# A change to a kernel

A Trainium2 kernel in raw Bass. Each change is traced through the code before it is run; then its result is given, and at the end why.

## The inputs

From the reference program:

~~~python
kernel_name = 'mk_gps_d2_gnn_r32_a1d1ba'
~~~

The reference program's inputs, by name, type and shape:

~~~text
x: float32 [3125, 256]
src: int32 [50000]
dst: int32 [50000]
edge_attr_3: float32 [50000, 3]
L0_gnn_W: float32 [256, 256]
L0_gnn_a_src: float32 [8, 32]
L0_gnn_a_dst: float32 [8, 32]
L0_gnn_edge_W: float32 [256, 3]
L0_gnn_edge_b: float32 [256]
L0_gnn_bias: float32 [256]
L0_mix_wq: float32 [256, 256]
L0_mix_wk: float32 [256, 256]
L0_mix_wv: float32 [256, 256]
L0_mix_wo: float32 [256, 256]
L0_mix_bo: float32 [256]
L0_mix_ln_k_g: float32 [64]
L0_mix_ln_k_b: float32 [64]
L0_mix_ln_v_g: float32 [64]
L0_mix_ln_v_b: float32 [64]
L0_ffn_gate_w: float32 [256, 8]
L0_ffn_gate_b: float32 [8]
L0_ffn_w1: float32 [8, 256, 1024]
L0_ffn_b1: float32 [8, 1024]
L0_ffn_w2: float32 [8, 1024, 256]
L0_ffn_b2: float32 [8, 256]
L1_gnn_W1: float32 [256, 512]
L1_gnn_att_src1: float32 [4, 128]
L1_gnn_att_dst1: float32 [4, 128]
L1_gnn_b1: float32 [512]
L1_gnn_W2: float32 [512, 256]
L1_gnn_att_src2: float32 [1, 256]
L1_gnn_att_dst2: float32 [1, 256]
L1_gnn_b2: float32 [256]
L1_mix_W_qkv: float32 [256, 384]
L1_mix_W_out: float32 [128, 256]
L1_mix_b_out: float32 [256]
L1_ffn_router_w: float32 [32, 256]
L1_ffn_router_b: float32 [32]
L1_ffn_W1: float32 [32, 256, 64]
L1_ffn_b1: float32 [32, 64]
L1_ffn_W2: float32 [32, 64, 256]
L1_ffn_b2: float32 [32, 256]
~~~

## The kernel

This version passes the check below. Parts that the changes do not touch are left out, as marked.

~~~python
from contextlib import ExitStack
import concourse.bass as bass
from concourse import mybir
F32 = mybir.dt.float32
BF16 = mybir.dt.bfloat16
I32 = mybir.dt.int32
FP8 = mybir.dt.float8e4
ALU = mybir.AluOpType
ACT = mybir.ActivationFunctionType
AX = mybir.AxisListType.X
P = 128
N = 3125
D = 256
E = 50000
NT = -(-N // P)
NLAST = N - (NT - 1) * P
NPAD = NT * P
U = 5
EB = 256
NB = -(-E // EB)
W = NB + NT - 1
SUB = EB // P
WS = W * SUB
WC = 2
WP = W // WC
BIG = 2.0 ** 100
NEG_SLOPE = 0.2
LN_EPS = 1e-5
H0, DH0 = 8, 32
MH, MD = 4, 64
E0, F0 = 8, 1024
CAP = -(-5 * N // (4 * E0))
H1, DH1 = 4, 128
E1, F1 = 32, 64
LH, LD = 4, 32
T1 = (NPAD - E1) // P + E1
ENC_ROWS = 3 * (3 * 3 + 1)
# ... lines 38 to 47 stand in the diff
BANKS = 8
EARLY0 = 30
HELD_AT = 5120
NBP = NB // 2
SRC_AT = WSP * (2 * H1 + 1) - NB * SUB
TERMS_AT = NT * 3 * (D + H0) // 2
PEN_AT = {H0: 9900, H1: 10300, 1: 3100}
class Program:
    def __init__(self, nc, stack):
        self.nc, self.stack, self.used = nc, stack, []
    def sbuf(self, name, shape, dt=F32):
        return self.stack.enter_context(self.nc.sbuf_tensor(name, shape, dt))
    def dram(self, name, shape, dt=F32):
        return self.nc.dram_tensor(name, shape, dt, kind="Internal").ap()
class Stage:
    def __init__(self, prog, name):
        self.prog, self.nc, self.name = prog, prog.nc, name
        self.stack = ExitStack()
        self.sems = []
        self.stale = prog.used
    def sem(self, name):
        s = self.nc.alloc_semaphore(f"{self.name}_{name}")
        self.sems.append(s)
        return s
    def sem_sw(self, name):
        return self.nc.alloc_semaphore(f"{self.name}_{name}")
    def sbuf(self, name, shape, dt=F32):
        return self.stack.enter_context(self.nc.sbuf_tensor(f"{self.name}_{name}", shape, dt))
    def psum(self, name, shape, dt=F32):
        return self.stack.enter_context(self.nc.psum_tensor(f"{self.name}_{name}", shape, dt))
    def block(self):
        return self.stack.enter_context(self.nc.Block())
    def clear_stale(self, pool):
        numbers = sorted(s.num for s in self.stale)
        first = 0
        for n in range(1, len(numbers) + 1):
            if n == len(numbers) or numbers[n] != numbers[n - 1] + 1:
                pool.sem_clear(range(numbers[first], numbers[n - 1] + 1))
                first = n
    def __enter__(self):
        return self
    def __exit__(self, *exc):
        self.stack.__exit__(*exc)
        for s in self.stale:
            self.nc.release_semaphore(s)
        self.prog.used = self.sems
        return False
def split3(step, out, value, rest):
    dve = step.engine
    step(dve.tensor_copy(out[0], value))
    step(dve.tensor_tensor(rest[0], value, out[0], ALU.subtract))
    step(dve.tensor_copy(out[1], rest[0]))
    step(dve.tensor_tensor(rest[1], rest[0], out[1], ALU.subtract))
    step(dve.tensor_copy(out[2], rest[1]))
def aligned(engine, first, last):
    return engine.bass.Fori(first, last, engines=[engine.engine], head_slot={engine.engine: 0})
def load_four(engine, values, low, high):
    return engine.bass.values_load_multi_w_load_instructions(values, engines=(engine.engine,), min_val=low, max_val=high)[1]
class Steps:
    def __init__(self, engine, sem):
        self.engine, self.sem, self.n = engine, sem, 0
    def __call__(self, ins):
        self.n += 1
        ins.then_inc(self.sem, 1)
        self.engine.wait_ge(self.sem, self.n)
def load_rows(sp, sem, dst, rows):
    return sp.dma_start(dst, rows.partition_broadcast(P).rearrange("p a d -> p (a d)")).then_inc(sem, 16)
def norm_tiles(st):
    T = {"stats": st.sbuf("ln_stats", [P, NT, 6])}
    for n in ("total", "gap", "within", "mean", "gap2", "within2", "var", "std", "rstd", "shift"):
        T[n] = st.sbuf("ln_" + n, [P, NT])
    return T
def chunk_moments(dve, step, K, T, c, s_var):
    part = slice(c * U, (c + 1) * U)
    stats = T["stats"]
    for t in range(c * U, (c + 1) * U):
        ins = dve.bn_stats(stats[:, t, :], K.x[:, t, :])
    step(ins)
    dve.tensor_tensor(T["total"][:, part], stats[:, part, 1], stats[:, part, 4], ALU.add)
    dve.tensor_tensor(T["gap"][:, part], stats[:, part, 1], stats[:, part, 4], ALU.subtract)
# ... lines 128 to 144 left out
def items_project_l0(prog, K, A):
    with Stage(prog, "items") as st:
# ... lines 147 to 150 left out
        R = DH0 + 1
# ... lines 152 to 218 left out
        s_rows = st.sem("rows")
# ... lines 220 to 233 left out
        def _(sp):
# ... lines 235 to 252 left out
            sp.dma_start(key_prev[:, :, :], key_flat[0:WS * P].rearrange("(c p e) -> p c e", c=WC, p=WP)).then_inc(s_rows, 16)
            sp.dma_start(key_next[:, :, :], key_flat[2:2 + WS * P].rearrange("(c p e) -> p c e", c=WC, p=WP)).then_inc(s_rows, 16)
# ... lines 255 to 327 left out
        def _(dve):
# ... lines 329 to 395 left out
            dve.wait_ge(s_rows, 32)
# ... lines 397 to 460 left out
        after = K.xn[:, 2:4, :].rearrange("p t d -> p (t d)")[:, 0:L].bitcast(I32)
# ... lines 462 to 617 left out
def linear_attention_l0(prog, K, A):
    with Stage(prog, "mix0") as st:
        GS, QR = 2 * SUB, 3
# ... lines 621 to 639 left out
        R = ENC_ROWS
# ... lines 641 to 655 left out
        s_gath, gathered = K.gath, list(K.gathered)
# ... lines 657 to 665 left out
        def _(sp):
# ... lines 667 to 678 left out
            for g in range(EARLY0):
                q = g % QR
                sp.wait_ge(s_gath[q], gathered[q] + 16 * GS * (g // QR + 1))
# ... lines 682 to 688 left out
        def _(pool):
            st.clear_stale(pool)
            for g in range(EARLY0):
# ... lines 692 to 694 left out
                for k in range(GS):
                    pool.indirect_dma_start(rows[:, q, k, :], None, K.table0[:, :],
                                            bass.IndirectOffsetOnAxis(ap=K.src_blk[:, g * GS + k:g * GS + k + 1], axis=0)).then_inc(s_gath[q], 16)
# ... lines 698 to 829 left out
        for q in range(QR):
            K.gathered[q] += 16 * GS * len(range(q, EARLY0, QR))
def edge_scores_l0(prog, K, A):
    H, C = H0, C0
    with Stage(prog, "score0") as st:
        G, Q, U2, QR = 2, 5, 2, 6
        GS = G * SUB
        R = ENC_ROWS
# ... lines 838 to 841 left out
        enc = flat[:, WS * H:WS * H + U2 * SUB * ROW0].rearrange("p (u n) -> p u n", u=U2)
        U3 = 3
        prod = flat[:, WS * H + U2 * SUB * ROW0:WS * H + (U2 + U3) * SUB * ROW0].rearrange("p (u n) -> p u n", u=U3)
# ... lines 845 to 848 left out
        ps_en = st.psum("ps_en", [P, U2, 512])
        ps_hd = st.psum("ps_hd", [P, U2, SUB, 512])
        s_load = [st.sem(f"load{q}") for q in range(Q)]
        s_gath, gathered = K.gath, list(K.gathered)
# ... lines 853 to 873 left out
        def _(sp):
# ... lines 875 to 883 left out
            def keep(n):
                g, q = EARLY0 + n, n % QR
                sp.wait_ge(s_gath[q], gathered[q] + 16 * GS * (n // QR + 1))
# ... lines 887 to 903 left out
        def _(pool):
            st.clear_stale(pool)
            for n in range(late):
# ... lines 907 to 910 left out
                for k in range(GS):
                    pool.indirect_dma_start(rows[:, q, k, :], None, K.table0[:, :],
                                            bass.IndirectOffsetOnAxis(ap=K.src_blk[:, g * GS + k:g * GS + k + 1], axis=0)).then_inc(s_gath[q], 16)
# ... lines 914 to 935 left out
        def _(act):
# ... lines 937 to 942 left out
            def sources(n):
                g, q = EARLY0 + n, n % QR
                act.wait_ge(s_gath[q], gathered[q] + 16 * GS * (n // QR + 1))
# ... lines 946 to 970 left out
        def _(dve):
# ... lines 972 to 983 left out
            def total(w):
                dve.wait_ge(s_prod, w + 1 + U2)
                dve.tensor_reduce(al[:, w * SUB:(w + 1) * SUB, :], prod[:, w % U3, :].rearrange("p (s h r) -> p s h r", s=SUB, h=H),
                                  AX, ALU.add).then_inc(s_red, 1)
            dve.sem_inc(s_prod, U2)
# ... lines 989 to 1014 left out
        for q in range(QR):
            K.gathered[q] += 16 * GS * len(range(q, late, QR))
def staged(H):
    return STAGED if H == H1 else STAGED_B
def by_block(K, H):
    return K.src_col if H == H1 else K.src_blk
# ... lines 1021 to 1030 left out
def store_rows(queue, K, kept, first, rows, count, s_free):
    Q = rows.shape[1]
    for n in range(count):
        q = n % Q
        queue.wait_ge(K.gath[q], K.gathered[q] + 16 * SUB * (n // Q + 1))
# ... lines 1036 to 1039 left out
def count_gathered(K, n, Q):
    for q in range(Q):
        K.gathered[q] += 16 * SUB * len(range(q, n, Q))
def edge_scores_l1(prog, K, name, H, C, RW, table, kept, A):
    with Stage(prog, name) as st:
        G, Q, QL = 2, 5, 10
# ... lines 1046 to 1055 left out
        at = WS * H1
        cols = 3 * TN if H == 1 else H * T3
        prod = flat[:, at:at + Q * GS * cols].rearrange("p (q k n) -> p q k n", q=Q, k=GS)
        at += Q * GS * H1 * T3
# ... lines 1060 to 1075 left out
        first, early = FIRST[H], EARLY[H]
# ... lines 1077 to 1213 left out
def segment_softmax(prog, K, name, H, C, keep_max=None, RW=0, table=None, kept=None, A=None):
    J = WSP // C
    R, L = C * H, J * P
    G = 4 if J % 4 == 0 else 2
    with Stage(prog, name) as st:
# ... lines 1219 to 1237 left out
        early, late = (EARLY[H], len(staged(H)) - EARLY[H]) if table is not None else (0, 0)
# ... lines 1239 to 1295 left out
                pe.wait_ge(s_exp, 1)
                if g >= 2:
                    pe.wait_ge(s_out, g - 1)
                for j in range(G):
                    ins = pe.transpose(ps_in[:, g % 2, j * R:(j + 1) * R], score[:, (g * G + j) * P:(g * G + j + 1) * P],
                                       K.ident[0:R, 0:R])
                ins.then_inc(s_back, 1)
            if keep_max is not None:
                for g in range(turns):
                    pe.wait_ge(s_diff, 2)
                    b = turns + g
                    if b >= 2:
                        pe.wait_ge(s_out, b - 1)
                    for j in range(G):
                        ins = pe.transpose(ps_in[:, b % 2, j * R:(j + 1) * R], run[:, (g * G + j) * P:(g * G + j + 1) * P],
                                           K.ident[0:R, 0:R])
                    ins.then_inc(s_back, 1)
        @block.scalar
        def _(act):
            for g in range(turns):
                act.wait_ge(s_turn, g + 1)
                act.activation(score[:, g * G * P:(g + 1) * G * P], ps_in[0:R, g % 2, 0:G * P], ACT.Copy).then_inc(s_score, 1)
            for t in range(mixed):
                act.wait_ge(s_mix, t + 1)
                act.activation(mix_out[:, t, :, :], ps_mix[:, t % 4, 0:D].rearrange("p (k n) -> p k n", k=2), ACT.Copy).then_inc(s_mixed, 1)
            act.wait_ge(s_diff, 1)
            act.activation(score[:, :], score[:, :], ACT.Exp).then_inc(s_exp, 1)
            def put(out, b):
                act.activation(out, ps_in[:, b % 2, 0:G * R].rearrange("p (j c h) -> p c j h", j=G, h=H), ACT.Copy).then_inc(s_out, 1)
            for g in range(turns):
                act.wait_ge(s_back, g + 1)
                put(al.rearrange("p (c j) h -> p c j h", j=J)[:, :, g * G:(g + 1) * G, :], g)
            if keep_max is not None:
                kept = keep_max.rearrange("p (c j) h -> p c j h", j=J)
                for g in range(turns):
                    act.wait_ge(s_back, turns + g + 1)
                    put(kept[:, :, g * G:(g + 1) * G, 0:H], turns + g)
                act.activation(keep_max[:, 0:WS, H], K.last_col[:, :], ACT.Copy).then_inc(s_out, 1)
                act.wait_ge(s_out, 2 * turns + 1)
        @block.vector
        def _(dve):
            n = [0]
            def step(ins):
                n[0] += 1
                ins.then_inc(s_step, 1)
                dve.wait_ge(s_step, n[0])
            dve.memset(ends_row[:, :, :, :, :], -BIG)
            step(dve.tensor_reduce(inner[:, :], pen[:, 1:L], AX, ALU.min))
            dve.tensor_tensor(ends[:, 0, 1:2], inner[:, :], pen[:, 0:1], ALU.min)
            step(dve.tensor_tensor(ends[:, 1, 1:2], inner[:, :], pen[:, L:L + 1], ALU.min))
            dve.wait_ge(s_score, turns)
            for d, (out, reset, data, last) in enumerate(((run[:, :], pen_p, score[:, :], L - 1),
                                                        (back[:, ::-1], pen_n[:, ::-1], run[:, ::-1], 0))):
                step(dve.tensor_tensor_scan(out, reset, data, -BIG, ALU.add, ALU.max))
                whole = (run if d == 0 else back)
                dve.tensor_copy(ends[:, d, 0:1], whole[:, last:last + 1]).then_inc(s_end, 1)
                dve.wait_ge(s_endrow, d + 1)
                step(dve.tensor_copy(ends_row[:, d, :, :, 1 - d:1 - d + C].rearrange("p a h c -> p a c h"),
                                     ps_row[0:1, 0, 0:2 * R].rearrange("p (a c h) -> p a c h", a=2, c=C)))
                order = slice(None) if d == 0 else slice(None, None, -1)
                flat = [ends_row[:, d, a, :, :].rearrange("p h c -> p (h c)")[:, order] for a in range(2)]
                step(dve.tensor_tensor_scan(lane[:, order], flat[1], flat[0], -BIG, ALU.add, ALU.max))
                dve.tensor_copy(carry_row[:, d, d:d + C + 1, :].rearrange("p c h -> p h c"),
                                lane[:, :].rearrange("p (h c) -> p h c", h=H)).then_inc(s_carry, 1)
                dve.wait_ge(s_carried, d + 1)
                step(dve.tensor_copy(carry[:, d:d + 1], ps_row[0:R, 1, 0:1]))
                step(dve.tensor_tensor_scan(out, reset, data, carry[:, d:d + 1], ALU.add, ALU.max))
            dve.tensor_tensor(score[:, :], score[:, :], back, ALU.subtract).then_inc(s_diff, 1)
            if mixed:
                for c in range(NT // U):
                    t = slice(c * U, (c + 1) * U)
                    dve.wait_ge(s_mixed, (c + 1) * U)
                    ins = dve.tensor_tensor(x_view[:, t, :, :], x_view[:, t, :, :], mix_out[:, t, :, :], ALU.add)
                step(ins)
            if keep_max is not None:
                dve.scalar_tensor_tensor(run[:, :], pen_n, -1.0 / BIG, back, ALU.mult, ALU.mult).then_inc(s_diff, 1)
                dve.wait_ge(s_diff, 2)
        count_gathered(K, late, KQ)
def aggregate(prog, K, name, H, RW, table, kept, acc, extra):
    X = extra.shape[2]
# ... lines 1376 to 1383 stand in the diff
        xn = K.xn[:, :, :].rearrange("p t d -> p (t d)")
        in_xn = xn.shape[1] // size
        more = K.arena_b if B > 1 else K.arena_a[:, acc.shape[1] * acc.shape[2]:]
        slots = [(xn[:, q * size:(q + 1) * size] if q < in_xn else more[:, (q - in_xn) * size:(q - in_xn + 1) * size]).rearrange("p (s r) -> p s r", s=SUB)
                 for q in range(QD + QS)]
        hot = st.sbuf("hot", [P, QH, SUB, P])
        ps = st.psum("ps", [P, U2, B, 512])
        s_gath, gathered = K.gath, list(K.gathered)
        s_rows = [st.sem(f"rows{q}") for q in range(QS)]
        s_ready, s_act, s_sum, s_acc, s_pad, s_one, s_away, s_clear = (
            st.sem(n) for n in ("ready", "act", "sum", "acc", "pad", "one", "away", "clear"))
        half = NT // 2 + 1
        by_act = HALF == SUB
        AHEAD = 3
        if by_act:
            away = st.sbuf("away", [P, 2, SUB, P])
            one = st.sbuf("one", [P, 1])
        direct = [w for w in range(W) if w not in STAGED]
# ... lines 1402 to 1411 stand in the diff
        def _(sp):
            for n, w in enumerate(STAGED):
                if n >= QS:
                    sp.wait_ge(s_sum, STAGED[n - QS] + 1)
                sp.dma_start(rows[w][:, :, 0:RW], kept[n * EB:(n + 1) * EB, :].rearrange("(s p) r -> p s r", p=P)).then_inc(s_rows[n % QS], 16)
        @block.gpsimd
        def _(pool):
            st.clear_stale(pool)
            if B * part > RW + X:
                for slot in slots:
                    pool.memset(slot[:, :, RW + X:], 0.0).then_inc(s_pad, 1)
            for n, w in enumerate(direct):
                if n >= QD:
                    pool.wait_ge(s_sum, direct[n - QD] + 1)
                for s in range(SUB):
                    pool.indirect_dma_start(rows[w][:, s, 0:RW], None, table,
                                            bass.IndirectOffsetOnAxis(ap=K.src_col[:, w * SUB + s:w * SUB + s + 1], axis=0)).then_inc(s_gath[n % QD], 16)
        @block.scalar
        def _(act):
            def one_hot(w):
                for s in range(SUB):
                    ins = act.activation(away[:, w % 2, s, :], K.iota_row[:, :], ACT.Abs, bias=K.rel_col[:, w * SUB + s:w * SUB + s + 1], scale=-1.0)
                ins.then_inc(s_away, 1)
                if w >= QH:
                    act.wait_ge(s_sum, w - QH + 1)
                act.wait_ge(s_away, w + 1)
                act.activation(hot[:, w % QH, :, :], away[:, w % 2, :, :], ACT.Relu, bias=one[:, 0:1], scale=-1.0).then_inc(s_act, 1)
            none = K.eps[:, 0:1].unsqueeze(2).broadcast_to([P, half, acc.shape[2]])
            act.activation(acc[:, 0:half, :], none, ACT.Copy, scale=0.0).then_inc(s_clear, 1)
            if by_act:
                act.wait_ge(s_one, 1)
                for w in range(AHEAD):
                    one_hot(w)
            for w in range(W):
                if by_act and w + AHEAD < W:
                    one_hot(w + AHEAD)
                act.wait_ge(*landed[w][0:2])
                act.activation(rows[w][:, :, RW:RW + X], extra[:, w * SUB:(w + 1) * SUB, :], ACT.Copy).then_inc(s_act, 1)
                if HALF < SUB:
                    for h in range(H):
                        cols = rows[w][:, 1, h * (RW // H):(h + 1) * (RW // H)]
                        ins = act.activation(cols, cols, ACT.Copy, scale=al[:, w * SUB + 1, h:h + 1])
                    ins.then_inc(s_act, 1)
        @block.tensor
        def _(pe):
            if B * part > RW + X:
                pe.wait_ge(s_pad, QD + QS)
            for w in range(W):
                u = w % U2
                pe.wait_ge(s_ready, per_ready * (w + 1))
                pe.wait_ge(s_act, min(2 * W, 2 * (w + 1) + AHEAD) if by_act else 2 * (w + 1))
                if w >= U2:
                    pe.wait_ge(s_acc, w - U2 + 2)
                for s in range(SUB):
                    for b in range(B):
                        ins = pe.matmul(ps[:, u, b, 0:part], lhsT=hot[:, w % QH, s, :], rhs=rows[w][:, s, b * part:(b + 1) * part],
                                        start=(s == 0), stop=(s == SUB - 1))
                ins.then_inc(s_sum, 1)
        @block.vector
        def _(dve):
            def message(i, j):
                w = i * J + j
                if not by_act:
                    dve.tensor_tensor(hot[:, j % QH, :, :], K.iota_row[:, :].unsqueeze(1).broadcast_to([P, SUB, P]),
                                      K.rel_col[:, bass.ds(w * SUB, SUB)].unsqueeze(2).broadcast_to([P, SUB, P]), ALU.is_equal).then_inc(s_ready, 1)
                sem, at, per_turn = landed[j]
                dve.wait_ge(sem, i * per_turn + at)
                view = rows[j][:, 0:HALF, 0:RW].rearrange("p s (h r) -> p (s h) r", h=H)
                dve.tensor_tensor(view, view, al[:, bass.ds(w * SUB, HALF), :].rearrange("p s h -> p (s h)").unsqueeze(2).broadcast_to([P, HALF * H, RW // H]),
                                  ALU.mult).then_inc(s_ready, 1)
            def add(i, j):
                w = i * J + j
                window = dve.value_load(K.window[0:1, bass.ds(w, 1)], min_val=0, max_val=NT - 1)
                dve.wait_ge(s_sum, w + 1)
                dve.wait_ge(s_acc, w + 1)
                out = acc[:, window, :].rearrange("p (b c) -> p b c", b=B)
                dve.tensor_tensor(out, out, ps[:, j % U2, :, 0:part], ALU.add).then_inc(s_acc, 1)
            if by_act:
                dve.memset(one[:, :], 1.0).then_inc(s_one, 1)
            same = K.eps[:, 0:1].unsqueeze(2).broadcast_to([P, NT - half, acc.shape[2]])
# ... lines 1492 to 1505 left out
        for q in range(QD):
            K.gathered[q] += 16 * SUB * (len(direct) // QD)
def aggregate_one(prog, K, table, kept, acc, extra):
    RW, X = D + 1, 2
    with Stage(prog, "sum_h1") as st:
        J, QH, U2, QS, QG, AHEAD = 20, 5, 4, 4, 8, 2
        al = K.al[:, 0:WS]
        ring = K.ring
        hot = st.sbuf("hot", [P, QH, SUB, P])
        one = st.sbuf("one", [P, QH, SUB, P])
        ps = st.psum("ps", [P, U2, 512])
        s_gath, gathered = K.gath, list(K.gathered)
        s_rows = [st.sem(f"rows{q}") for q in range(QS)]
# ... lines 1519 to 1522 left out
        landed = {}
        for n, b in enumerate(direct):
            landed[b] = (s_gath[n % QG], gathered[n % QG] + 16 * SUB * (n // QG + 1))
        for n, b in enumerate(STAGED_B):
            landed[b] = (s_rows[n % QS], 16 * (n // QS + 1))
        def wait_place(engine, b):
            if b >= RING:
                engine.wait_ge(s_sum, QH + b - RING + NT)
        block = st.block()
        @block.sync
        def _(sp):
            for n, b in enumerate(STAGED_B):
                wait_place(sp, b)
                if n >= QS:
                    sp.wait_ge(*landed[STAGED_B[n - QS]])
                sp.dma_start(ring[:, b % RING, :, :], kept[n * EB:(n + 1) * EB, :].rearrange("(s p) r -> p s r", p=P)).then_inc(s_rows[n % QS], 16)
        @block.gpsimd
        def _(pool):
            st.clear_stale(pool)
            for n, b in enumerate(direct):
                wait_place(pool, b)
                if n >= QG:
                    pool.wait_ge(*landed[direct[n - QG]])
                for s in range(SUB):
                    pool.indirect_dma_start(ring[:, b % RING, s, :], None, table,
                                            bass.IndirectOffsetOnAxis(ap=K.src_blk[:, b * SUB + s:b * SUB + s + 1], axis=0)).then_inc(s_gath[n % QG], 16)
        @block.scalar
        def _(act):
            none = K.eps[:, 0:1].unsqueeze(2).broadcast_to([P, half, acc.shape[2]])
            act.activation(acc[:, 0:half, :], none, ACT.Copy, scale=0.0).then_inc(s_clear, 1)
            for b in range(NB):
                act.wait_ge(*landed[b])
                act.sem_inc(s_have, 1)
        @block.tensor
        def _(pe):
            pe.sem_inc(s_sum, QH)
            with aligned(pe, 0, turns) as i:
                for j in range(J):
                    w, q, u = i * J + j, j % QH, j % U2
# ... lines 1562 to 1575 left out
        def _(dve):
            def one_hots(i, j):
                w, q = i * J + j, j % QH
# ... lines 1579 to 1585 left out
            def add(i, j):
                w = i * J + j
                window = dve.value_load(K.window[0:1, bass.ds(w, 1)], min_val=0, max_val=NT - 1)
                dve.wait_ge(s_sum, QH + 1 + w)
                dve.wait_ge(s_acc, U2 + w)
                out = acc[:, window, :]
                dve.tensor_tensor(out, out, ps[:, j % U2, 0:RW + X], ALU.add).then_inc(s_acc, 1)
            same = K.eps[:, 0:1].unsqueeze(2).broadcast_to([P, NT - half, acc.shape[2]])
            dve.sem_inc(s_acc, U2 - 1)
# ... lines 1595 to 1606 left out
            dve.wait_ge(s_acc, U2 + W)
        for n in range(len(direct)):
            K.gathered[n % QG] += 16 * SUB
def aggregate_l0(prog, K):
    H, acc = H0, K.acc0
    R = DH0 + 1
    with Stage(prog, "sum0") as st:
        Q, J = 10, 20
# ... lines 1615 to 1620 left out
        s_rows = [st.sem(f"rows{q}") for q in range(Q)]
# ... lines 1622 to 1625 left out
        def _(sp):
            with aligned(sp, 0, turns) as i:
                for j in range(J):
# ... lines 1629 to 1632 left out
                    sp.dma_start(rows[:, q, :, :], K.edge_h0[bass.ds(blocks[j % 4] * EB, EB), :].rearrange("(s p) r -> p s r", p=P)).then_inc(s_rows[q], 16)
# ... lines 1634 to 1667 left out
        def _(dve):
            def message(i, j):
# ... lines 1670 to 1674 left out
                dve.wait_ge(s_rows[q], 16 * (i * (J // Q) + j // Q + 1))
# ... lines 1676 to 1711 left out
        logits, tmp, hot, before, placed = (st.sbuf(n, [P, NT, E0]) for n in ("logits", "tmp", "hot", "before", "placed"))
# ... lines 1713 to 1955 left out
def join_project_l1(prog, K, A):
    TOP, LIMIT = 3.4028234663852886e38, 1.0e4
    R = DH1 + 1
    HD = H1 * DH1
    with Stage(prog, "join0") as st:
# ... lines 1961 to 1964 left out
        row = K.arena_a[:, 6 * HD + 3 * U * D:6 * HD + 3 * U * D + U * H1 * R].rearrange("p (u n) -> p u n", u=U)
        mask = st.sbuf("mask", [P, U, D], I32)
        w = st.sbuf("w", [P, 2, HD])
        w_att = st.sbuf("w_att", [P, 2, 2 * H1])
# ... lines 1969 to 1999 left out
        def _(pe):
            def project(t):
# ... lines 2002 to 2009 left out
                for k in range(2):
                    ins = pe.matmul(ps_a[:, t % 2, 0:2 * H1], lhsT=K.xn_t[:, k, t * P:(t + 1) * P], rhs=w_att[:, k, :], start=(k == 0), stop=(k == 1))
# ... lines 2012 to 2024 left out
        def _(act):
# ... lines 2026 to 2034 left out
            def out(t):
# ... lines 2036 to 2041 left out
                act.activation(K.att_n[:, t, 0:2 * H1], ps_a[:, t % 2, 0:2 * H1], ACT.Copy).then_inc(s_att, 1)
# ... lines 2043 to 2063 left out
        def _(dve):
# ... lines 2065 to 2097 left out
            for a in range(2):
                dve.tensor_reduce(w_att[:, :, a * H1:(a + 1) * H1], tmp[:, 2 * a:2 * a + 2, :].rearrange("p k (h d) -> p k h d", h=H1), AX, ALU.add).then_inc(s_wa, 1)
# ... lines 2100 to 2104 left out
def linear_attention_l1(prog, K, A):
    KD = LH * LD
    with Stage(prog, "mix1") as st:
# ... lines 2108 to 2110 left out
        RW = H1 * (DH1 + 1)
# ... lines 2112 to 2116 left out
        G = -(-N // 512)
# ... lines 2118 to 2132 left out
        def _(sp):
# ... lines 2134 to 2136 left out
            store_rows(sp, K, K.kept1, 0, held, FIRST[H1], s_free)
        @block.gpsimd
        def _(pool):
            st.clear_stale(pool)
            gather_rows(pool, K, K.table1, held, STAGED[0:FIRST[H1]], s_free)
# ... lines 2142 to 2214 left out
        count_gathered(K, FIRST[H1], KQ)
# ... lines 2216 to 2235 left out
def middle_l1(prog, K, A):
    R = DH1 + 1
    HW = H1 * DH1
    with Stage(prog, "mid1") as st:
# ... lines 2240 to 2247 left out
        own = K.al[:, 2 * HW:2 * HW + 4 * H1 * R].rearrange("p (u n) -> p u n", u=4)
        tiles = weight_tiles(st, H1)
# ... lines 2250 to 2279 left out
        def _(pool):
# ... lines 2281 to 2283 left out
            for t in range(NT):
# ... lines 2285 to 2287 left out
                pool.tensor_tensor(u2[:, t % 2, :].rearrange("p (h d) -> p h d", h=H1),
                                   own[:, t % 4, :].rearrange("p (h r) -> p h r", r=R)[:, :, 0:DH1],
                                   f2[:, t, :].unsqueeze(2).broadcast_to([P, H1, DH1]), ALU.mult).then_inc(s_u2, 1)
# ... lines 2291 to 2332 left out
        def _(dve):
# ... lines 2334 to 2341 left out
            ext = acc[:, :, H1 * R:H1 * R + H1 + 1]
            step(dve.tensor_copy(tiles["den"][:, :, :], acc[:, :, DH1:H1 * R:R]))
            self_weights(dve, act_exp, step, K, tiles["den"], ext[:, :, 0:H1], ext[:, :, H1], H1, tiles)
# ... lines 2345 to 2357 left out
            for t in range(NT):
# ... lines 2359 to 2361 left out
                for h in range(H1):
# ... lines 2363 to 2381 left out
        upto, before, placed = (K.arena_b[:, k * WIDE:(k + 1) * WIDE].rearrange("p (t e) -> p t e", e=E1) for k in range(3))
# ... lines 2383 to 2386 left out
        which = st.sbuf("which", [P, T1])
# ... lines 2388 to 2495 left out
def experts_l1(prog, K, A):
    with Stage(prog, "moe1") as st:
        Q, U2, AHEAD = 8, 2, 5
# ... lines 2499 to 2506 left out
        ps_t, ps_h, ps_y = (st.psum(n, [P, U2, 512]) for n in ("ps_t", "ps_h", "ps_y"))
# ... lines 2508 to 2522 left out
        def _(pe):
            def turn_rows(i, q):
# ... lines 2525 to 2527 left out
                for k in range(2):
                    ins = pe.transpose(ps_t[:, q % U2, k * P:(k + 1) * P], rows[:, q, k * P:(k + 1) * P], K.ident[:, :])
                ins.then_inc(s_t, 1)
            def up(i, q):
                j = i * Q + q
                pe.wait_ge(s_xt, j + 1 + U2)
                pe.wait_ge(s_ht, j + 1)
                for k in range(2):
                    ins = pe.matmul(ps_h[:, q % U2, 0:P], lhsT=w[:, q, k * F1:k * F1 + P], rhs=xs_t[:, q, k * P:(k + 1) * P], start=(k == 0), stop=(k == 1))
                ins.then_inc(s_h, 1)
            def down(i, q):
                j = i * Q + q
                pe.wait_ge(s_ht, j + 1 + U2)
                pe.wait_ge(s_yb, j + 1)
                pe.matmul(ps_y[:, q % U2, 0:D], lhsT=h_t[:, q, :], rhs=w2[:, q, :], start=True, stop=True).then_inc(s_y, 1)
# ... lines 2543 to 2563 left out
        def _(act):
# ... lines 2565 to 2568 left out
            act.sem_inc(s_ht, U2)
# ... lines 2570 to 2572 left out
            def turn(i, tail=False):
                for q in range(Q):
# ... lines 2575 to 2582 left out
                    act.activation(h_t[0:F1, q, :], ps_h[0:F1, q % U2, 0:P], ACT.Relu, bias=b1[:, bass.ds(expert, 1)]).then_inc(s_ht, 1)
# ... lines 2584 to 2587 left out
        def _(dve):
            def turned(i, q):
# ... lines 2590 to 2592 left out
                dve.tensor_copy(xs_t[:, q, :], ps_t[:, q % U2, 0:2 * P]).then_inc(s_xt, 1)
            def result(i, q, stored=True):
# ... lines 2595 to 2598 left out
                dve.tensor_scalar(y[:, q, :], ps_y[:, q % U2, 0:D], 0.0, None, ALU.max).then_inc(s_yb, 1)
# ... lines 2600 to 2609 left out
            dve.sem_inc(s_xt, U2)
            dve.sem_inc(s_yb, U2)
# ... lines 2612 to 2622 left out
        def _(pool):
            st.clear_stale(pool)
            with pool.Fori(0, turns) as i:
                for q in range(Q):
                    j = i * Q + q
                    pool.wait_ge(s_yb, j + 1 + U2)
# ... lines 2629 to 2657 left out
def stages(prog, K, A, out):
# ... lines 2659 to 2668 left out
    for H, C, RW, table, kept, acc in ((H1, C1, H1 * (DH1 + 1), K.table1, K.kept1, K.acc1),
# ... lines 2670 to 2673 left out
        if H == H1:
# ... lines 2675 to 2683 left out
def build(nc, A, out):
    with ExitStack() as stack:
# ... lines 2686 to 2722 left out
        K.al = prog.sbuf("al", [P, WSP * (2 * H1 + 1)])
# ... lines 2724 to 2728 left out
        K.table1 = prog.dram("table1", [NPAD, H1 * (DH1 + 1)])
# ... lines 2730 to 2732 left out
        K.kept1 = prog.dram("kept1", [len(STAGED) * EB, H1 * (DH1 + 1)])
        K.kept2 = prog.dram("kept2", [len(STAGED_B) * EB, D + 1])
        width = H1 * (DH1 + 1) + H1 + 1
# ... lines 2736 to 2743 left out
        K.gath = [nc.alloc_semaphore(f"gath{q}") for q in range(8)]
        K.gathered = [0] * 8
# ... lines 2746 to 2793 left out
~~~

## The check

Each version is built for the chip and then run in the instruction-level simulator with its race detector on. The run must end, and the outputs must be finite and agree with the reference within bounds. A version can fail by a data race, a semaphore race, a deadlock, NaN or inf, wrong values, a read of memory that it has not written, or a refusal by the build. The simulator fills memory that was never written with NaN and refuses most reads of bytes that still belong to an earlier tile.

## Change 1, to the kernel above

~~~diff
--- before.py
+++ after.py
@@ -38,10 +38,10 @@
 WSP = 448
 C0, C1, C2 = 16, 32, 112
 ROW0 = H0 * (DH0 + 1)
-J1 = 20
-STAGED = [w for w in range(W) if w % 10 in (2, 5, 8)]
+J1 = 44
+STAGED = [w for w in range(W) if w % 11 in (2, 6, 9)]
 FIRST = {H1: 16, 1: 0}
-EARLY = {H1: 56, 1: 58}
+EARLY = {H1: 50, 1: 58}
 KQ = 5
 STAGED_B = [b for b in range(NB) if b % 3 == 1]
 RING = 37
@@ -1376,8 +1376,8 @@
     B = 1 if RW <= 512 else 2
     part = -(-(RW + X) // B)
     with Stage(prog, name) as st:
-        U2, QH, J = 4, 5, J1
-        QS, QD = 3, 7
+        U2, QH, J = 4, 4, J1
+        QS, QD = 3, 8
         size = SUB * B * part
         HALF = 1 if B > 1 else SUB
         al = K.al[:, 0:WS * H].rearrange("p (s h) -> p s h", h=H)
@@ -1402,10 +1402,10 @@
         rows, landed = {}, {}
         for n, w in enumerate(direct):
             rows[w] = slots[n % QD]
-            landed[w] = (s_gath[n % QD], gathered[n % QD] + 16 * SUB * (n // QD + 1), 2 * 16 * SUB)
+            landed[w] = (s_gath[n % QD], gathered[n % QD] + 16 * SUB * (n // QD + 1), 4 * 16 * SUB)
         for n, w in enumerate(STAGED):
             rows[w] = slots[QD + n % QS]
-            landed[w] = (s_rows[n % QS], 16 * (n // QS + 1), 2 * 16)
+            landed[w] = (s_rows[n % QS], 16 * (n // QS + 1), 4 * 16)
         per_ready = 1 if by_act else 2
         block = st.block()
         @block.sync
~~~

### Trace

1. The hunks in order.
- Constants: `J1` 20→44. `STAGED` goes from residues (2,5,8) mod 10 to (2,6,9) mod 11. `EARLY[H1]` goes 56→50. These touch the loop length in `aggregate`, the split between `kept1` rows and direct gathers, and the prefetch shares of `edge_scores_l1` and `segment_softmax`.
- `aggregate`: `QH` 5→4 (`hot` slots) and `QD` 7→8 (direct row slots, `K.gath` semaphores, slot addresses).
- `landed`: the per-turn increments go from 2 to 4 DMA rounds.

2. Counts. NT = 25, NB = 196, W = 196+24 = 220, SUB = 2, WS = 440. 220/44 = 5 turns exactly. The period 11 fits 20 times, so STAGED has 60 members (66 before) and `direct` has 160 (154 before). The largest staged window is 209+9 = 218. `kept1` has `len(STAGED) * EB` rows and follows to 15360. The SP read at n = 59 covers rows 15104..15359, inside it.

3. Does the table of the first turn serve every turn? DVE uses `rows[j]` and `landed[j]` with j in 0..43 for w = 44i+j. One turn has 4 periods of 11, so 32 direct and 12 staged windows. 32 % 8 = 0 and 12 % 3 = 0, so slots repeat each turn. Each direct slot gets 32/8 = 4 windows per turn, each two DMAs of 16, giving 4*16*SUB = 128. Each staged slot gets 4 DMAs, giving 64. Both match the new constants.
Example: j = 2 is staged n = 0, at 16. In turn 2, w = 90 = 11*8+2, so n = 24 and slot 0, with target 16*(24/3+1) = 144 = 2*64+16. Example: j = 43 has residue 10, direct n = 31, slot 7, round 3, offset 128. In turn 4, w = 219 is n = 159, 32*(19+1) = 640 = 4*128+128. Closed.

4. Do `j % QH` and `w % QH` agree? DVE writes `hot[:, j % QH, :, :]`; PE reads `hot[:, w % QH, s, :]`. 44 % 4 = 0, so they agree on every turn. QH = 5 would have failed with 44, since 44 % 5 = 4. PSUM uses `j % U2` and `w % U2` with U2 = 4; 44 % 4 = 0 again.

5. Is a `hot` slot free when DVE overwrites it? For H1, RW = 4*129 = 516, so B = 2, HALF = 1, `by_act` is False and DVE makes the one-hots. `message` has no wait of its own on `s_sum`; the order comes from an earlier `add`, whose `dve.wait_ge(s_sum, w + 1)` says PE finished w. If message w+3 follows add w-1, it overwrites slot (w+3)%4 = (w-1)%4, last read by matmul w-1, already waited for. A distance of 3 therefore just fits four slots. A distance of 4 before the corresponding add would race or need five slots. `AHEAD = 3` is declared in this stage, but the DVE loop that interleaves `message` and `add` is left out (1492 to 1505). The visible constant fits; the actual distance stays open.

6. The row slots. X = 5 (H1+1, consistent with `width`), part = ceil(521/2) = 261, B*part = 522, size = 1044. `in_xn` = 6400//1044 = 6, so slots 0..5 end at 6264 of 6400 in `xn`. Slots 6..10 sit in `arena_b` at 0..5219; before, ten slots ended at 4175. The new slot is `arena_b[4176:5220]`. Is it in bounds, and does it hit a live buffer? The allocation of `arena_b` is left out. `al` takes 1760 elements of `K.al`, apart from the arenas. `HELD_AT` = 5120 with five 1032-wide held slots ends at 10280, just below `PEN_AT[H1]` = 10300, which hints at an arena well above 5220, although which arena is unprinted. Those prefetch buffers serve stages before the sum. Nothing printed lives in that span during `aggregate`.

7. Padding: 522 > 521, so Pool runs one memset per slot over 11 slots, each incrementing `s_pad` by 1. PE waits `QD + QS` = 11. The new slot's column 521 is therefore written before any matmul reads it. Columns 0..515 come from the DMA and 516..520 from ACT's `extra` copy.

8. Reuse of row slots. Pool waits `pool.wait_ge(s_sum, direct[n - QD] + 1)` before gather n ≥ 8, so the last matmul that read the slot is complete. SP waits likewise on `STAGED[n - QS] + 1`. First trips: direct is 0,1,3,4,5,7,8,10,11; n = 8 is window 11 and waits for sum 0. Staged n = 3 is window 13 and waits for sum 2. Each producer waits on a window 10 or more back, while a message distance of 3 or 4 needs only near windows, so no cycle appears. At the end, n = 159 waits for `direct[151]` = 11*18+10 = 208, and w = 219 is direct.

9. Gather semaphores. QD = 8 uses `K.gath[0..7]`, exactly the 8 allocated. Each slot's 20 rounds of 32 give 640. The close `16 * SUB * (len(direct) // QD)` adds 16*2*20 = 640 with no remainder. `gathered` is copied at stage entry, so slot 7 starts from its accounted base. Each round's two DMAs share one semaphore, and the wait takes their full total of 32. The next round is issued only after `s_sum` of the window, which followed that wait, so another round's increments cannot fill it. The Trainium skill's DMA page warns about partial counts shared by DMAs in flight; here the full sum of both is required, so the warning is met.

10. The prefetch split. FIRST = 16 rows go in `mix1`, 34 in the scores (40 before), and `segment_softmax` takes len(STAGED)-50 = 10, the same as before. 16+34+10 = 60, so every `kept1` block has a producer if the hidden loops follow `first, early`. 34 is not a multiple of KQ = 5; does the accounting cope? `count_gathered` uses `len(range(q, n, Q))`: slots 0..3 get 7, slot 4 gets 6. `store_rows` waits by `n // Q + 1` per slot, which agrees. The H = 1 values, 58 and 7, already have remainders. Closed in the printed lines.

11. The second half on ACT. ACT scales `rows[w][:, 1, ...]` and writes columns from 516; DVE scales `rows[j][:, 0:HALF, 0:RW]` with HALF = 1. These are disjoint. PE needs `s_ready` 2(w+1) and `s_act` 2(w+1), each with two increments per window on the printed lines. `s_clear` counts apart, so depth and turn length do not shift these values.

12. Space: `hot` shrinks by 2*128*4 = 1024 bytes per partition and no new tensor is allocated. The DVE loop body grows from 20 to 44 windows; the Trainium skill gives the instruction cache size as a matter of refetching, not correctness.

13. Weighing. Slot, ring and semaphore arithmetic all close for the new period. The riskiest new access is DVE's one-hot write into four slots, closed by `dve.wait_ge(s_sum, w + 1)` in `add` provided the distance is the declared 3. Second is slot 10 in `arena_b` up to element 5219, whose bound is unseen. No printed line leads to a failure. The forecast is a pass, with a data race on `hot` as the main remaining risk.

Verdict before the run: it passes the check (chance of passing: 80 in 100).

### Result

The version passed the check. It also gave the right result on a Trainium2 chip.

## Why change 1 passed

A near version failed with a data race:

~~~text
RaceCondition: Single-core race (core 0)
WRITE(sum_h4_hot) without proper synchronization with prior op READ(sum_h4_hot) which is PE instruction #5259, but this WRITE is only synchronized with PE instructions through #5257.
Prior Instruction I-22126 :  PE Matmult out=[dt.float32@sum_h4_ps_set+512:[[4096, 128], [1, 261]]] in=[dt.float32@arena_b_set+4437:[[6600, 128], [1, 261]], dt.float32@sum_h4_hot_set:[[1280, 128], [1, 128]]] start_tensor_calc=True stop_tensor_calc=False tile_size=(128, 128) tile_position=(0, 0) 
[cut]
~~~

From that version to this one:

~~~diff
--- before.py
+++ after.py
@@ -39,5 +39,5 @@
 C0, C1, C2 = 16, 32, 112
 ROW0 = H0 * (DH0 + 1)
-J1 = 22
+J1 = 44
 STAGED = [w for w in range(W) if w % 11 in (2, 6, 9)]
 FIRST = {H1: 16, 1: 0}
@@ -1377,5 +1377,5 @@
     part = -(-(RW + X) // B)
     with Stage(prog, name) as st:
-        U2, QH, J = 4, 5, J1
+        U2, QH, J = 4, 4, J1
         QS, QD = 3, 8
         size = SUB * B * part
@@ -1403,8 +1403,8 @@
         for n, w in enumerate(direct):
             rows[w] = slots[n % QD]
-            landed[w] = (s_gath[n % QD], gathered[n % QD] + 16 * SUB * (n // QD + 1), 2 * 16 * SUB)
+            landed[w] = (s_gath[n % QD], gathered[n % QD] + 16 * SUB * (n // QD + 1), 4 * 16 * SUB)
         for n, w in enumerate(STAGED):
             rows[w] = slots[QD + n % QS]
-            landed[w] = (s_rows[n % QS], 16 * (n // QS + 1), 2 * 16)
+            landed[w] = (s_rows[n % QS], 16 * (n // QS + 1), 4 * 16)
         per_ready = 1 if by_act else 2
         block = st.block()
~~~

The riskiest place is the agreement between the DVE loop, which indexes by `j`, and PE, which indexes by `w`. DVE writes `hot[:, j % QH, :, :]` and adds `ps[:, j % U2, :, 0:part]`; PE reads `hot[:, w % QH, s, :]` and writes `ps[:, u, b, 0:part]` with `u = w % U2`. With w = i*J + j these match only if J is a multiple of QH and of U2. `U2, QH, J = 4, 4, J1` with `J1 = 44` meets both. The kernel before the change met it with 20, 5 and 4.

The near version had J = 22, QH = 5, U2 = 4: 22 % 5 = 2 and 22 % 4 = 2. In the message the prior matmul reads `hot` slot 0, PSUM u = 0, b = 1 and `arena_b` at 4437 = 4*1044 + 261, which is row slot 10. Slot 0 of five, u = 0 and a residue of 9 mod 11 fit w = 20. The write is then likely turn 1, j = 0 (w = 22): it went to slot 0, still being read, where w % 5 names slot 2, last used by window 17. The reported synchronization through #5257 fits sums known through window 19. The PSUM mismatch at 22 was also present; its effect was not run separately. The deciding rule comes from the code; the message shows it broken.

The trace in hindsight. The forecast was right. Step 4 decided it: it tested both moduli and even noted that QH = 5 fails with 44. Step 5 rested on the left-out interleaving of `message` and `add`, using `AHEAD = 3` as a guess at the distance; the pass settles that four slots suffice in the simulator. If the write is window 22, the message has sums known through window 19 there, one window more than the 18 that four slots need. Step 6 left the bound of `arena_b` open; the message prints a row of 6600, above the last element 5219. Its remark that nothing printed lives in that span leaves other users unseen, as many lines are omitted. Step 10 rested on hidden prefetch loops; the pass supports their agreement.

To carry over. When the unroll length of a rolled loop changes, check, for every ring that one engine indexes by the in-turn counter and another by the global one, that the number of windows using it in one turn is a multiple of its slots (the unroll length itself where every window uses the ring, as for `hot` and PSUM), and that the per-turn semaphore increments match the rounds in one turn.
